# A change to a kernel

A Trainium2 kernel in raw Bass. Each change is traced through the code before it is run; then its result is given, and at the end why.

## The inputs

From the reference program:

~~~python
kernel_name = 'mk_prb_d2_jaxref_r8_7497d0'
~~~

The reference program's inputs, by name, type and shape:

~~~text
L0_attn_x: float32 [1, 2048, 128]
L0_attn_wq: float32 [1024, 128]
L0_attn_w_kv_down: float32 [64, 128]
L0_attn_w_k_up: float32 [1024, 64]
L0_attn_w_v_up: float32 [1024, 64]
L0_attn_wo: float32 [128, 1024]
L0_ffn_weight: float32 [128, 128]
L0_ffn_ln_gamma: float32 [128]
L0_ffn_ln_beta: float32 [128]
L1_attn_q_weight: float32 [128, 16, 8]
L1_attn_v_weight: float32 [128, 16, 8]
L1_attn_out_w: float32 [128, 128]
L1_attn_out_b: float32 [128]
L1_ffn_cn_w1: float32 [128, 128]
L1_ffn_cn_b1: float32 [128]
L1_ffn_cn_w2: float32 [128, 64]
L1_ffn_cn_b2: float32 [64]
L1_ffn_cn_w3: float32 [64, 32]
L1_ffn_cn_b3: float32 [32]
L1_ffn_cn_w4: float32 [32, 1]
L1_ffn_cn_b4: float32 [1]
L1_ffn_gc_w1: float32 [128, 64]
L1_ffn_gc_b1: float32 [64]
L1_ffn_gc_w2: float32 [64, 32]
L1_ffn_gc_b2: float32 [32]
L1_ffn_gc_w3: float32 [32, 1]
L1_ffn_gc_b3: float32 [1]
L1_ffn_adaptive_range: float32 [1]
~~~

## The kernel

This version passes the check below. Parts that the changes do not touch are left out, as marked.

~~~python
from contextlib import ExitStack
import concourse.bass as bass
from concourse import mybir
F32 = mybir.dt.float32
BF16 = mybir.dt.bfloat16
F16 = mybir.dt.float16
I32 = mybir.dt.int32
ALU = mybir.AluOpType
ACT = mybir.ActivationFunctionType
AX = mybir.AxisListType
P = 128
S = 2048
D = 128
H = 16
HD = 64
L = 64
PAIRS = H // 2
CH = 512
NCH = S // CH
NT = S // P
UNITS = sum((4 * c + 4) // 2 for c in range(NCH))
LAG = 3
WORK_BANKS = 3
HIGH_LAG = 2
WB = P + HD
WCOLS = PAIRS * WB
# ... lines 27 to 31 left out
LCOLS = 2 * L + 2
LOW = L + 2
TWIST_SIGNS = (1.0, -1.0, -1.0, 1.0)
# ... lines 35 to 40 stand in the diff
MAXES = len(PIECES)
PER_SLOT = 2
AHEAD = 13
ROPES = 2 * NCH
# ... lines 45 to 56 left out
    first, second, last = [], [], []
# ... lines 58 to 81 left out
PROLOGUE = [("rope", r) for r in range(2 * ROPES)]
for _p in range(AHEAD * PER_SLOT):
    PROLOGUE += [("max", _p)] + ([("mrow", CHUNK_MAXED[_p])] if _p in CHUNK_MAXED else [])
BODY = plan(range(START, SLOTS + START), 0, True)
LAST = plan(range(START, SLOTS + START), 0, False)
BEFORE = len(PROLOGUE) + len(in_order(plan(range(START), 0, True)))
FIRST = (len(in_order(BODY)) - BEFORE) % WORK_BANKS
# ... lines 89 to 94 stand in the diff
    with ExitStack() as ctx:
        def sb(name, shape, dt=F32):
            return ctx.enter_context(nc.sbuf_tensor(name, shape, dt))
        def ps(name, shape):
            return ctx.enter_context(nc.psum_tensor(name, shape, F32))
        def sem(name):
            return ctx.enter_context(nc.semaphore(name))
        ST = ps("ST", [P, 3, CH])
        WK = ps("WK", [P, WORK_BANKS, CH])
        OO = ps("OO", [P, 2, CH])
        OU, RS = OO[:, 0, :], OO[:, 1, :]
        X = sb("X", [P, NT, D])
        XN = sb("XN", [P, NT, D])
        ACC = sb("ACC", [P, NT, D])
        XNT = sb("XNT", [P, S])
        XH = sb("XH", [P, S], F16)
        XL = sb("XL", [P, S], F16)
        LT = sb("LT", [P, S], F16)
        LS = sb("LS", [P, NT, LCOLS], F16)
        COS = sb("COS", [P, S])
        SIN = sb("SIN", [P, S])
        WQH = sb("WQH", [P, WCOLS + WB], F16)
        WQL = sb("WQL", [P, WCOLS + WB], F16)
        WKH = sb("WKH", [P, WCOLS + WB], F16)
        WKL = sb("WKL", [P, WCOLS + WB], F16)
        GGH = sb("GGH", [P, PAIRS * D], F16)
        GGL = sb("GGL", [P, PAIRS * D], BF16)
        MA = sb("MA", [P, mats.shape[1]])
        CO = sb("CO", [P, cols.shape[1]])
        RW = sb("RW", [1, rows.shape[1]])
        QS = sb("QS", [P, 2, S], F16)
        QM = sb("QM", [HD + 1, 2, S], F16)
        KK = sb("KK", [P, 2, S], F16)
        KL = sb("KL", [HD + 1, 2, S], F16)
        SG = sb("SG", [P, 4, S], F16)
        PR = sb("PR", [P, PBUF, 2, CH])
        PL = sb("PL", [P, PBUF, 2, CH], F16)
        ON = sb("ON", [P, NT, 2, L])
        OTH = sb("OTH", [P, 2, CH], F16)
        OTL = sb("OTL", [P, 2, CH], F16)
        RL = sb("RL", [P, 2, 4])
        MP = sb("MP", [P, NT, 4])
        NM = sb("NM", [P, NT])
        MT = sb("MT", [4, 2, P], F16)
        ST6 = sb("ST6", [P, NT, 6])
        MV = sb("MV", [P, NT, 2])
        SD = sb("SD", [P, NT])
# ... lines 142 to 150 stand in the diff
        MK = sb("MK", [P, 2, P], BF16)
        EPSC = sb("EPSC", [P, 2])
        WT = sb("WT", [P, 2 * D])
        M1 = sb("M1", [P, 2, D])
        RAW = PR[:, :, :, :].rearrange("p b j n -> p (b j n)")
        WQ = RAW[:, 0:WCOLS]
        WKU = RAW[:, WCOLS:2 * WCOLS]
        WV = ON[0:HD, 0:H // 2, :, :].rearrange("p t j l -> p (t j) l")
        WO = PL[0:HD, :, :, :].bitcast(F32).rearrange("p b j n -> p (b j n)").rearrange("p (h m) -> p h m", h=H)
        Z = XN
        ZT = XNT
        RB = XN[:, :, :].rearrange("p (b t) d -> p b (t d)", b=RB_BUFS)
        RB0 = ACC[:, :, :].rearrange("p (b t) d -> p b (t d)", b=RB_BUFS)
        TW = SG[:, 0:2, :].bitcast(F32).rearrange("p a n -> p (a n)")
        H1 = PR[:, :, 0, :]
        H2 = PR[:, 0:2, 1, :]
        S0 = XN[:, :, :].rearrange("p (c t) d -> p c (t d)", c=NCH)
# ... lines 168 to 174 stand in the diff
        NB = (WK[:, 0, :], WK[:, 1, :], OU, RS)
# ... lines 176 to 200 stand in the diff
        rope_product, rope_swapped = sem("rope_product"), sem("rope_swapped")
        high_ready, low_ready = sem("high_ready"), sem("low_ready")
# ... lines 203 to 211 left out
        rl_ready, acc_ready = sem("rl_ready"), sem("acc_ready")
        x1_stats, x1_std, x1n, x1t, x1t_copied = (sem("x1_stats"), sem("x1_std"), sem("x1n"), sem("x1t"),
                                                  sem("x1t_copied"))
        m1_ready, m1_copied = sem("m1_ready"), sem("m1_copied")
# ... lines 216 to 222 left out
        def first_block(w):
            return w[:, 0:WB]
# ... lines 225 to 228 left out
        def bank_read(kind, a, e, i, back=0):
            if kind == "rope":
                return rope_product, i * (2 * ROPES) + ((e // 2 - back) * (2 * ROPES) + a + 1)
# ... lines 232 to 234 left out
                return mt_copied, i * (2 * NCH) + ((e - 2 * back) * NCH + a + 1)
            chunks = (e // 2 - back) * NCH + a + 1
# ... lines 237 to 253 stand in the diff
                sp.wait_ge(low_ready, i * (2 * NCH) + (n + NCH))
                if pair_:
                    sp.wait_ge(scores_ready, 2 * (i * SLOTS + (slot + 1) * UNITS))
                for at, of in STACKS[slot]:
                    sp.dma_start(QS[at:at + HD // 2, slot, :], SG[of:of + HD // 2, 0, :]).then_inc(stacked[slot], 16)
                    sp.dma_start(QS[HD + at:HD + at + HD // 2, slot, :], SG[of:of + HD // 2, 1, :]).then_inc(stacked[slot], 16)
            def stack_k(slot, i, pair_):
                n = pair_ * (2 * NCH)
                sp.wait_ge(high_ready, i * (2 * NCH) + (n + 2 * NCH))
                for at, of in STACKS[slot]:
                    sp.dma_start(KK[at:at + HD // 2, slot, :], SG[of:of + HD // 2, 2, :]).then_inc(stacked[slot], 16)
                    sp.dma_start(KK[HD + at:HD + at + HD // 2, slot, :], SG[of:of + HD // 2, 2, :]).then_inc(stacked[slot], 16)
                    sp.dma_start(QM[at:at + HD // 2, slot, :], SG[of:of + HD // 2, 0, :]).then_inc(stacked_low[slot], 16)
# ... lines 267 to 306 left out
            for c in range(NCH):
                sp.wait_ge(y_done, c + 1)
                sp.dma_start(out.rearrange("(t p) d -> p t d", p=P)[:, 4 * c:4 * c + 4, :],
                             X[:, 4 * c:4 * c + 4, :]).then_inc(stored, 16)
            sp.wait_ge(stored, 16 * NCH)
        @block.tensor
        def _(pe):
            def tile_T(src_tile, c, copied, n):
                bank = B4[c]
# ... lines 316 to 340 stand in the diff
                    if h % 8 == 0:
                        pe.wait_ge(zt_copied, h // 8 + 1)
                    q0, n = h % 2 * L, h // 2
                    mm = pe.matmul(GG_BANKS[n // 4][q0:q0 + L, n % 4 * D:(n % 4 + 1) * D], WV[:, h, :], WO[:, h, :],
                                   start=True, stop=True, skip_group_check=True)
# ... lines 346 to 352 stand in the diff
                    for t in range(4):
                        mm = pe.transpose(ZT_BANKS[c][:, t * P:(t + 1) * P], Z[:, 4 * c + t, :], mat(IDENT))
                    mm.then_inc(zt_ready, 1)
            def ffn(c):
                pe.wait_ge(wf_ready, 1)
                pe.wait_ge(gg_used, 2)
                pe.wait_ge(z_ready, 1)
                if c >= 2:
                    pe.wait_ge(acc_ready, c - 1)
                for t in range(4):
                    mm = pe.matmul(FFN_BANKS[c][:, t * P:(t + 1) * P],
# ... lines 364 to 366 left out
            def rope(kind, c, n, block_, swapped=0):
                bank = WK[:, bank_of(n), :]
                cs = slice(c * CH, (c + 1) * CH)
                def w(t):
                    at = block_ * WB + swapped * HD
                    return t[:, at:at + P] if isinstance(block_, int) else t[:, bass.ds(at, P)]
                if kind == 0:
                    pe.matmul(bank, w(WQH), XH[:, cs], start=True, stop=False)
                    pe.matmul(bank, w(WQH), XL[:, cs], start=False, stop=False)
                    mm = pe.matmul(bank, w(WQL), XH[:, cs], start=False, stop=True)
                else:
                    pe.matmul(bank, w(WKH), LT[:, cs], start=True, stop=False)
                    mm = pe.matmul(bank, w(WKL), LT[:, cs], start=False, stop=True)
                mm.then_inc(rope_ready, 1)
# ... lines 381 to 444 left out
            def pair(i, slots, more, before=None):
# ... lines 446 to 469 left out
                for w, (first, second, last) in slots.items():
# ... lines 471 to 489 left out
                    for use in last:
                        work(*use)
            pe.wait_ge(const_ready, 1)
            for n, (kind, a) in enumerate(PROLOGUE):
                if n >= WORK_BANKS:
# ... lines 495 to 518 stand in the diff
                        pe.sem_inc(unit_summed, PBUF)
                        pe.wait_ge(stacked_low[0], STACKED // 2)
                        pe.wait_ge(kl_ready, 1)
                    if SCORES_AFTER <= a < SCORES_AFTER + LAG:
# ... lines 523 to 525 left out
                            pe.wait_ge(mrow_stacked[c % 2], 16)
                        scores(g, 0, 0)
# ... lines 528 to 534 stand in the diff
            pair(PAIRS - 1, LAST, False)
            pe.wait_ge(normed, H * NCH)
            pe.wait_ge(probs_ready, 2 * H * UNITS)
            pe.wait_ge(acc_ready, PAIRS * NCH + NCH)
            def layer_1(n):
                cs = slice(n % NCH * CH, (n % NCH + 1) * CH)
# ... lines 541 to 546 left out
            def layer_2(cyc, p):
                pe.wait_ge(h1_ready, cyc * NCH + 2 * p + 2)
                for j in range(2):
                    mm = pe.matmul(NB[2 * p][64 * j:64 * j + 64, :], mat(CW2, P, 64), H1[:, 2 * p + j, :],
# ... lines 551 to 623 left out
        def _(v):
            chain = [0]
            def link(ins):
                chain[0] += 1
                ins.then_inc(dve, 1)
                v.wait_ge(dve, chain[0])
# ... lines 630 to 717 stand in the diff
                    v.wait_ge(gg_high, q + 1)
                    v.scalar_tensor_tensor(out=GGL[:, at], in0=GG_BANKS[q], scalar=SC[:, 6:7], in1=GGH[:, at],
                                           op0=ALU.mult, op1=ALU.subtract).then_inc(gg_used, 1)
            def add_ffn(c):
                if c == 0:
                    v.wait_ge(low_ready, 2 * NCH)
                v.wait_ge(ffn_ready, c + 1)
                v.scalar_tensor_tensor(out=ACC[:, 4 * c:4 * c + 4, :].rearrange("p t d -> p (t d)"),
                                       in0=FFN_BANKS[c], scalar=SC[:, 5:6],
# ... lines 727 to 733 stand in the diff
                v.tensor_reduce(MP[:, t, k // CH:k // CH + 1], WK[:, bank_of(n), 0:w], AX.X, ALU.max)\
                    .then_inc(piece_done, 1)
            def best_of(c, i, e):
                v.wait_ge(piece_done, (i * (2 * MAXES) + e * MAXES) + max(p for p, d in CHUNK_MAXED.items() if d == c) + 1)
                v.tensor_reduce(NM[:, 4 * c:4 * c + 4], MP[:, 4 * c:4 * c + 4, 0:c + 1], AX.X, ALU.max)\
# ... lines 739 to 794 left out
            def stats(c):
# ... lines 796 to 799 left out
                for t in range(4 * c, 4 * c + 4):
                    last = v.bn_aggr(MV[:, t, :], ST6[:, t, :])
                last.then_inc(x1_stats, 1)
            def pair(i, slots, more):
                for w, (first, second, last) in slots.items():
# ... lines 805 to 809 left out
                    works(last, i)
                    for kind, c, e, _ in first:
                        if kind == "out" and e == 1 and not more and c < NCH - 1:
                            stats(c)
# ... lines 814 to 831 stand in the diff
                        best_of(CHUNK_MAXED[a], 0, 0)
                    if a in between:
# ... lines 834 to 839 stand in the diff
                    mrow_copy(a, n, a)
# ... lines 841 to 847 left out
            for t in range(NT):
                v.tensor_scalar(XN[:, t, :], ACC[:, t, :], MV[:, t, 0:1], RD[:, t:t + 1],
                                ALU.subtract, ALU.mult).then_inc(x1n, 1)
# ... lines 851 to 863 left out
            for cyc in range(CYCLES):
                for c in range(NCH):
# ... lines 866 to 872 left out
                    last = v.tensor_scalar(TW[:, cs], TW[:, cs], TC[:, 1:2], None, ALU.mult)
                link(last)
                for c in range(NCH):
                    cs = slice(c * CH, (c + 1) * CH)
                    v.wait_ge(th_ready, cyc * NCH + c + 1)
                    prod = v.tensor_tensor(TH[:, c, :], TH[:, c, :], TW[:, cs], ALU.mult)
                    if cyc < CYCLES - 1:
                        link(prod)
                        v.tensor_tensor(COS[:, cs], S0[:, c, :], TH[:, c, :], ALU.add).then_inc(cn_out, 1)
                    else:
                        prod.then_inc(cn_out, 1)
            for c in range(NCH):
                v.wait_ge(y_ready, c + 1)
                v.tensor_tensor(X[:, 4 * c:4 * c + 4, :].rearrange("p t d -> p (t d)"),
                                ACC[:, 4 * c:4 * c + 4, :].rearrange("p t d -> p (t d)"),
# ... lines 888 to 908 stand in the diff
                act.activation(SG[:, 2 * kind, c * CH:(c + 1) * CH], rb[:, k % RB_BUFS, :], ACT.Copy).then_inc(high_ready, 1)
            def probs(g, units):
                c, k0 = UNIT[g % UNITS]
                act.wait_ge(unit_summed, units + g + 1)
                for j in range(2):
                    n0 = max(0, k0 + j - 4 * c) * P
                    act.wait_ge(scores_ready, 2 * (units + g) + j + 1)
                    act.activation(PR[:, g % PBUF, j, n0:CH], ST[:, scores_bank(g - LAG, j), n0:CH], ACT.Exp,
                                   scale=SC[:, 0:1]).then_inc(probs_ready, 1)
            def turn_highs(c, n, done):
                act.wait_ge(turned, done)
                act.wait_ge(acc_ready, done + (NCH - 2))
                act.activation(OTH[:, c % 2, :], WK[:, bank_of(n), :], ACT.Copy).then_inc(turn_high, 1)
            def pair(i, slots, more):
                for w, (first, second, last) in slots.items():
                    if more and rope_of_slot(w, HIGH_LAG):
# ... lines 925 to 929 left out
                        high(k, i * ROPES + (pairs * ROPES + k))
# ... lines 931 to 933 left out
                    if w + LAG < SLOTS or more:
# ... lines 935 to 954 stand in the diff
                act.activation(GGH[:, q * CH:(q + 1) * CH], GG_BANKS[q], ACT.Copy, scale=SC[:, 6:7]).then_inc(gg_high, 1)
# ... lines 956 to 963 left out
            act.activation(SD[:, :], MV[:, :, 1], ACT.Sqrt, bias=EPSC[:, 0:1]).then_inc(x1_std, 1)
# ... lines 965 to 971 left out
            for cyc in range(CYCLES):
# ... lines 973 to 992 left out
                for c in range(NCH):
# ... lines 994 to 996 left out
                    act.activation(TH[:, c, :], NB[c], ACT.Tanh, bias=TC[:, 10:11], scale=0.5).then_inc(th_ready, 1)
        @block.gpsimd
# ... lines 999 to 1012 stand in the diff
            def low(k, n, rb=RB):
                part, cs = rotated(k)
                pool.wait_ge(high_ready, n + 1)
                pool.tensor_tensor(SG[:, part + 1, cs], rb[:, k % RB_BUFS, :], SG[:, part, cs], ALU.subtract)\
# ... lines 1017 to 1041 stand in the diff
                for j in range(2):
                    n0 = max(0, k0 + j - 4 * c) * P
                    pool.wait_ge(probs_ready, 2 * (units + g) + j + 1)
                    pool.tensor_tensor(PL[:, b, j, n0:CH], PR[:, b, j, n0:CH], PH[:, b, j, n0:CH], ALU.subtract)\
# ... lines 1046 to 1059 left out
def causal(transposed):
    import numpy as np
    m = np.triu(np.full((P, P), NEG, np.float32), 1)
    return m.T if transposed else m
# ... lines 1064 to 1069 left out
def kernel(**inputs):
# ... lines 1071 to 1078 left out
    def wide(a):
        a = a if a.ndim == 2 else a[None, :]
        full = np.zeros((P, D), np.float32)
        full[:a.shape[0], :a.shape[1]] = a
        return full
    q1, v1 = (g[f"L1_attn_{n}_weight"].reshape(D, D) for n in "qv")
# ... lines 1085 to 1092 stand in the diff
    vecs = [g[c + "b1"], np.tile(g[c + "b2"], 2), np.tile(g[c + "b3"], 4), np.broadcast_to(g[c + "b4"], (P,)),
            g[z + "b1"], g[z + "b2"], np.broadcast_to(g[z + "b3"], (P,)),
            np.broadcast_to(g["L1_ffn_adaptive_range"], (P,)), np.repeat(TWIST_SIGNS, P // 4),
            g["L0_ffn_ln_gamma"], g["L0_ffn_ln_beta"]]
    cols = np.zeros((P, len(vecs)), np.float32)
    for n, vec in enumerate(vecs):
# ... lines 1099 to 1101 left out
    arrays = dict(
        x=g["L0_attn_x"][0], wqT=interleaved(wq), wkT=interleaved(wk),
        wv=g["L0_attn_w_v_up"], woT=g["L0_attn_wo"].T, mats=np.concatenate([wide(m) for m in mats], 1),
        cols=cols, rows=np.concatenate([g["L1_attn_out_b"], np.ones(P, np.float32)])[None, :],
# ... lines 1106 to 1114 left out
~~~

## The check

Each version is built for the chip and then run in the instruction-level simulator with its race detector on. The run must end, and the outputs must be finite and agree with the reference within bounds. A version can fail by a data race, a semaphore race, a deadlock, NaN or inf, wrong values, a read of memory that it has not written, or a refusal by the build. The simulator fills memory that was never written with NaN and refuses most reads of bytes that still belong to an earlier tile. The race detector takes semaphore waits and drains, with what follows from them, as order. Queue order serves between TensorE's matmuls and transposes, except in the row-tile case below; on another engine it does not order a compute instruction's write after an earlier compute instruction's read, whatever the distance. It also counts as data races, when nothing orders them, two engines on one PSUM bank and 32-partition quadrant, reads included; two matmuls from different row tiles of one tiling mode into one bank and quadrant; and two Pool instructions in which different Q7 cores both read or both write the same 16 partitions, the cores being counted from each operand's start partition. A wait on an engine's compute instruction covers its earlier compute instructions. Most reads of SBUF or PSUM bytes last written under another tensor's name are refused, padding included.

## Change 1, to the kernel above

~~~diff
--- before.py
+++ after.py
@@ -35,6 +35,8 @@
 NEG = -1.0e30
 LN_EPS, FFN_EPS, EPS, QB = 1e-5, 1e-3, 1e-5, 128.0
 CYCLES = 3
+EARLY_MATS = 4
+Z_BEFORE = 8
 UNIT = [(c, k) for c in range(NCH) for k in range(0, 4 * c + 4, 2)]
 CHUNK_END = {u: c for u, (c, k) in enumerate(UNIT) if k == 4 * c + 2}
 PIECES = [(t, k, min(CH, (t + 1) * P - k)) for t in range(NT) for k in range(0, (t + 1) * P, CH)]
@@ -89,6 +91,7 @@
 PEELED = plan(range(START), FIRST + len(PROLOGUE), True)
 FFN_AFTER = (13, 15, 17, 19)
 SCORES_AFTER = 21
+COUPLING_AFTER = (20, 21, 23)
 PIECES_BEFORE = (START + AHEAD) * PER_SLOT
 ROWS_BEFORE = sum(kind == "mrow" for kind, *_ in PROLOGUE + in_order(PEELED))
 def build(nc, x, wqT, wkT, wv, woT, mats, cols, rows, cosT, sinT, out):
@@ -142,9 +145,16 @@
         RD = sb("RD", [P, NT])
         RD2 = sb("RD2", [P, NT])
         AM = sb("AM", [P, 6])
+        AMX = sb("AMX", [P, 2])
+        DG = sb("DG", [3, 2, 3])
         AMG = sb("AMG", [P, 6])
         EX = sb("EX", [P, 6])
         IV = sb("IV", [P, 6])
+        ONES = sb("ONES", [P, P])
+        NR = sb("NR", [P, NT])
+        WDH = sb("WDH", [P, P], F16)
+        WDL = sb("WDL", [P, P], F16)
+        IDH = sb("IDH", [P, P], F16)
         SC = sb("SC", [P, 8])
         TC = sb("TC", [P, 16])
         IDB = sb("IDB", [P, P], BF16)
@@ -168,7 +178,8 @@
         H3 = PR[:, 2, 1, :]
         TH = PL[:, :, :, :].bitcast(F32).rearrange("p b j n -> p b (j n)")
         B4 = (ST[:, 0, :], ST[:, 1, :], ST[:, 2, :], WK[:, 2, :])
-        LATS_BANKS = (OU, RS)
+        LAT_BANKS = (ST[:, 0, :], ST[:, 1, :], ST[:, 2, :], RS)
+        LATS_BANKS = tuple(bank.bitcast(F16) for bank in (OU, RS))
         GG_BANKS = (ST[:, 0, :], ST[:, 1, :])
         ZT_BANKS = (ST[:, 0, :], ST[:, 1, :], RS, ST[:, 2, :])
         FFN_BANKS = (OU, RS, OU, RS)
@@ -176,25 +187,29 @@
         PH = PR[:, :, :, :].bitcast(BF16).rearrange("p b j (n two) -> p b j n two", two=2)[:, :, :, :, 1]
         def mat(n, rows_=P, cols_=D):
             return MA[0:rows_, n * D:n * D + cols_]
-        (IDENT, WD2, W_FFN, MASK_QK, MASK_KQ, Q1, Q1T, V1, WO1T, BLK,
+        (IDENT, WD2, MASK_QK, MASK_KQ, W_FFN, Q1, Q1T, V1, WO1T, BLK,
          CW1, CW2, CW3, CW4, GW1, GW2, GW3) = range(17)
         (C_B1, C_B2, C_B3, C_B4, G_B1, G_B2, G_B3, AR, SIGN, GAMMA, BETA) = range(11)
-        x_in, w_in, m_in = sem("x_in"), sem("w_in"), sem("m_in")
+        x_in, w_in = [sem(f"x_in{c}") for c in range(NCH)], sem("w_in")
+        m_in, rest_in = sem("m_in"), sem("rest_in")
         t_in, g_in = sem("t_in"), sem("g_in")
         dve = sem("dve_chain")
         pool = sem("pool_chain")
         var_ready, std_ready = sem("var_ready"), sem("std_ready")
         xn_ready, xnt_ready, xt_copied = sem("xn_ready"), sem("xnt_ready"), sem("xt_copied")
-        split_ready, am_ready, amg_ready = sem("split_ready"), sem("am_ready"), sem("amg_ready")
-        iv_ready, wd_ready, w0_high, w0_ready = sem("iv_ready"), sem("wd_ready"), sem("w0_high"), sem("w0_ready")
+        split_ready, am_ready = sem("split_ready"), sem("am_ready")
+        am_turned, dg_ready, am_spread = sem("am_turned"), sem("dg_ready"), sem("am_spread")
+        rd_ready, var2_ready, std2_ready = sem("rd_ready"), sem("var2_ready"), sem("std2_ready")
+        iv_ready, wd_scaled, wd_high = sem("iv_ready"), sem("wd_scaled"), sem("wd_high")
+        wd_ready, w0_high, w0_ready = sem("wd_ready"), sem("w0_high"), sem("w0_ready")
         latt_ready, latt_high, latt_used = sem("latt_ready"), sem("latt_high"), sem("latt_used")
-        lats_ready, lats_high, lats_used = sem("lats_ready"), sem("lats_high"), sem("lats_used")
+        lats_ready, lats_used = sem("lats_ready"), sem("lats_used")
         gg_ready, gg_scale, gg_high, gg_used = sem("gg_ready"), sem("gg_scale"), sem("gg_high"), sem("gg_used")
         w_scaled, w_high, w_low = sem("w_scaled"), sem("w_high"), sem("w_low")
         const_ready, kl_ready = sem("const_ready"), sem("kl_ready")
         rd2_ready, z_scaled = sem("rd2_ready"), sem("z_scaled")
         z_ready, zt_ready, zt_copied = sem("z_ready"), sem("zt_ready"), sem("zt_copied")
-        zmax_ready, zmaxg_ready, wf_ready = sem("zmax_ready"), sem("zmaxg_ready"), sem("wf_ready")
+        z_scale, z_clipped, wf_ready = sem("z_scale"), sem("z_clipped"), sem("wf_ready")
         ffn_ready = sem("ffn_ready")
         rope_ready, max_ready, mrow_ready = sem("rope_ready"), sem("max_ready"), sem("mrow_ready")
         turned, out_ready = sem("turned"), sem("out_ready")
@@ -237,17 +252,20 @@
             return (turn_low, i * NCH + chunks) if kind == "turn" else (acc_ready, i * NCH + (chunks + NCH))
         @block.sync
         def _(sp):
-            sp.dma_start(X[:, :, :], x.rearrange("(t p) d -> p t d", p=P)).then_inc(x_in, 16)
-            sp.dma_start(MA[:, :], mats).then_inc(m_in, 16)
-            sp.dma_start(CO[:, :], cols).then_inc(m_in, 16)
-            sp.dma_start(RW[:, :], rows).then_inc(m_in, 16)
+            for c in range(NCH):
+                sp.dma_start(X[:, 4 * c:4 * c + 4, :], x.rearrange("(t p) d -> p t d", p=P)[:, 4 * c:4 * c + 4, :])\
+                    .then_inc(x_in[c], 16)
+            sp.dma_start(MA[:, 0:EARLY_MATS * D], mats[:, 0:EARLY_MATS * D]).then_inc(m_in, 16)
             sp.dma_start(WQ[:, :], wqT).then_inc(w_in, 16)
             for half in range(2):
                 sp.dma_start(WKU[half * L:half * L + L, :], wkT).then_inc(w_in, 16)
             sp.dma_start(COS[:, :], cosT).then_inc(t_in, 16)
             sp.dma_start(SIN[:, :], sinT).then_inc(t_in, 16)
+            sp.dma_start(CO[:, :], cols).then_inc(rest_in, 16)
+            sp.dma_start(RW[:, :], rows).then_inc(rest_in, 16)
             sp.dma_start(WV[:, :, :], wv.rearrange("(h d) l -> d h l", d=HD)).then_inc(g_in, 16)
             sp.dma_start(WO[:, :, :], woT.rearrange("(h d) m -> d h m", d=HD)).then_inc(g_in, 16)
+            sp.dma_start(MA[:, EARLY_MATS * D:], mats[:, EARLY_MATS * D:]).then_inc(rest_in, 16)
             def stack_q(slot, i, pair_):
                 n = pair_ * (2 * NCH)
                 sp.wait_ge(high_ready, i * (2 * NCH) + (n + NCH))
@@ -316,25 +334,47 @@
                 for t in range(4):
                     mm = pe.transpose(bank[:, t * P:(t + 1) * P], src_tile(4 * c + t), mat(IDENT))
                 mm.then_inc(n, 1)
-            pe.wait_ge(m_in, 48)
+            pe.wait_ge(m_in, 16)
             for c in range(NCH):
                 pe.wait_ge(xn_ready, 4 * c + 4)
                 tile_T(lambda t: XN[:, t, :], c, None, xnt_ready)
-            pe.matmul(RS[:, 0:D], mat(V1), mat(Q1), start=True, stop=True).then_inc(m1_ready, 1)
-            pe.wait_ge(wd_ready, 1)
-            for c in range(NCH):
-                pe.wait_ge(xt_copied, c + 1)
-                pe.matmul(B4[c], WT[:, 0:P], XNT[:, c * CH:(c + 1) * CH], start=True, stop=True).then_inc(latt_ready, 1)
-            pe.wait_ge(m1_copied, 1)
-            pe.matmul(RS[:, 0:D], M1[:, 0, :], mat(WO1T), start=True, stop=True).then_inc(m1_ready, 1)
+            def turn_maxima(k, n):
+                pe.wait_ge(am_ready, k + 1)
+                pe.transpose(OU[0:n, 0:P], AM[:, 3 * k:3 * k + n], mat(IDENT)).then_inc(am_turned, 1)
+            def spread_maxima(k, n):
+                pe.wait_ge(dg_ready, k + 1)
+                mm = pe.matmul(OU[:, P:P + n], ONES[0:n, :], DG[0:n, k, 0:n], start=True, stop=True,
+                               skip_group_check=True)
+                if k:
+                    mm = pe.matmul(OU[:, P + n:P + n + 1], ONES[:, :], AM[:, 5:6], start=True, stop=True,
+                                   skip_group_check=True)
+                mm.then_inc(am_spread, 1)
+            turn_maxima(0, 3)
+            spread_maxima(0, 3)
+            def latent(c):
+                pe.wait_ge(wd_ready, 1)
+                pe.wait_ge(split_ready, c + 1)
+                cs = slice(c * CH, (c + 1) * CH)
+                pe.matmul(LAT_BANKS[c], WDH[:, :], XH[:, cs], start=True, stop=False)
+                pe.matmul(LAT_BANKS[c], WDH[:, :], XL[:, cs], start=False, stop=False)
+                pe.matmul(LAT_BANKS[c], WDL[:, :], XH[:, cs], start=False, stop=True).then_inc(latt_ready, 1)
             def latent_by_token():
-                pe.wait_ge(m1_copied, 3)
+                pe.wait_ge(latt_used, NCH)
                 for g in range(2):
                     for t in range(8):
-                        mm = pe.matmul(LATS_BANKS[g][:, t * L:(t + 1) * L],
-                                       XNT[:, (8 * g + t) * P:(8 * g + t + 1) * P], WT[:, 0:L],
-                                       start=True, stop=True, skip_group_check=True)
+                        mm = pe.transpose(LATS_BANKS[g][:, t * P:(t + 1) * P], LT[:, (8 * g + t) * P:(8 * g + t + 1) * P],
+                                          IDH[:, :])
                     mm.then_inc(lats_ready, 1)
+            def coupling(k):
+                if k == 0:
+                    pe.wait_ge(rest_in, 48)
+                    pe.wait_ge(gg_used, 2)
+                    pe.wait_ge(acc_ready, NCH)
+                    pe.matmul(RS[:, 0:D], mat(V1), mat(Q1), start=True, stop=True).then_inc(m1_ready, 1)
+                else:
+                    pe.wait_ge(m1_copied, k)
+                    lhs, rhs = ((M1[:, 0, :], mat(WO1T)), (mat(Q1T), M1[:, 1, :]))[k - 1]
+                    pe.matmul(RS[:, 0:D], lhs, rhs, start=True, stop=True).then_inc(m1_ready, 1)
             def latent_to_model():
                 pe.wait_ge(g_in, 32)
                 for h in range(H):
@@ -346,7 +386,7 @@
                     if h % 8 == 7:
                         mm.then_inc(gg_ready, 1)
             def ffn_transposes():
-                pe.wait_ge(z_scaled, 1)
+                pe.wait_ge(z_scaled, NT)
                 pe.wait_ge(lats_used, 2)
                 pe.wait_ge(latt_used, NCH)
                 for c in range(NCH):
@@ -495,24 +535,31 @@
                     was, b = PROLOGUE[n - WORK_BANKS]
                     pe.wait_ge({"rope": rope_product, "max": piece_done, "mrow": mt_copied}[was], b + 1)
                 if kind == "rope":
-                    if n == 0:
-                        pe.wait_ge(w0_ready, 2)
+                    kind_, c = divmod(a // 2, NCH)
+                    pe.wait_ge(w0_ready, kind_ + 1)
                     if bank_of(n + FIRST) == 2:
-                        pe.wait_ge(latt_used, NCH)
-                    pe.wait_ge(split_ready, a // 2 % NCH + 1)
-                    rope(a // (2 * NCH), a // 2 % NCH, n + FIRST, 0, a % 2)
-                    if a == NCH:
-                        pe.wait_ge(m1_copied, 2)
-                        pe.matmul(RS[:, 0:D], mat(Q1T), M1[:, 1, :], start=True, stop=True).then_inc(m1_ready, 1)
-                    if a == 2 * NCH - 1:
+                        pe.wait_ge(xt_copied, NCH)
+                    if kind_:
+                        pe.wait_ge(latt_used, c + 1)
+                    else:
+                        pe.wait_ge(split_ready, c + 1)
+                    rope(kind_, c, n + FIRST, 0, a % 2)
+                    if not kind_ and a % 2:
+                        latent(c)
+                    if a == 2 * ROPES - 1:
                         latent_by_token()
-                    if a == 2 * ROPES - 1:
                         ffn_transposes()
                         latent_to_model()
                 elif kind == "max":
                     if a == 0:
                         pe.wait_ge(stacked[0], STACKED)
                     max_piece(a, n + FIRST, 0)
+                    if a == 0:
+                        turn_maxima(1, 2)
+                    if a == 1:
+                        spread_maxima(1, 2)
+                    if a in COUPLING_AFTER:
+                        coupling(COUPLING_AFTER.index(a))
                     if a in FFN_AFTER:
                         ffn(FFN_AFTER.index(a))
                     if a == SCORES_AFTER:
@@ -528,7 +575,7 @@
                         scores(g, 1, 0)
                 else:
                     mrow(a, n + FIRST, 0, 0)
-            pe.wait_ge(acc_ready, NCH)
+            pe.wait_ge(m1_copied, 3)
             pair(0, PEELED, True, before=[(kind, a, 0) for kind, a in PROLOGUE])
             with pe.Fori(0, PAIRS - 1) as i:
                 pair(i, BODY, True)
@@ -630,88 +677,109 @@
             v.memset(EPSC[:, 0:1], LN_EPS)
             v.memset(EPSC[:, 1:2], FFN_EPS)
             v.memset(LS[:, :, L:LOW], 1.0)
+            v.memset(ONES[:, :], 1.0)
             for w in (WQH, WQL, WKH, WKL):
                 v.memset(w[:, WCOLS:WCOLS + WB], 0.0)
             link(v.memset(AM[:, :], 0.0))
-            v.wait_ge(x_in, 16)
-            for t in range(NT):
-                last = v.bn_stats(ST6[:, t, :], X[:, t, :])
-            link(last)
-            for t in range(NT):
-                last = v.bn_aggr(MV[:, t, :], ST6[:, t, :])
-            last.then_inc(var_ready, 1)
-            v.wait_ge(std_ready, 1)
-            link(v.reciprocal(RD[:, :], SD[:, :]))
-            for t in range(NT):
-                v.tensor_scalar(XN[:, t, :], X[:, t, :], MV[:, t, 0:1], RD[:, t:t + 1],
-                                ALU.subtract, ALU.mult).then_inc(xn_ready, 1)
+            def reciprocal_std(c):
+                ts = slice(4 * c, 4 * c + 4)
+                v.wait_ge(std_ready, c + 1)
+                link(v.reciprocal(RD[:, ts], SD[:, ts]))
+                v.scalar_tensor_tensor(out=NR[:, ts], in0=MV[:, ts, 0], scalar=-1.0, in1=RD[:, ts],
+                                       op0=ALU.mult, op1=ALU.mult).then_inc(rd_ready, 1)
+            for c in range(NCH):
+                v.wait_ge(x_in[c], 16)
+                for t in range(4 * c, 4 * c + 4):
+                    last = v.bn_stats(ST6[:, t, :], X[:, t, :])
+                link(last)
+                for t in range(4 * c, 4 * c + 4):
+                    last = v.bn_aggr(MV[:, t, :], ST6[:, t, :])
+                last.then_inc(var_ready, 1)
+                if c:
+                    reciprocal_std(c - 1)
+            reciprocal_std(NCH - 1)
             link(v.tensor_tensor(RD2[:, :], MV[:, :, 1], RD[:, :], ALU.mult))
-            v.tensor_tensor(RD2[:, :], RD2[:, :], RD[:, :], ALU.mult).then_inc(var_ready, 1)
-            v.wait_ge(m_in, 48)
+            v.tensor_tensor(RD2[:, :], RD2[:, :], RD[:, :], ALU.mult).then_inc(var2_ready, 1)
+            v.wait_ge(m_in, 16)
             v.tensor_reduce(AM[:, 1:2], mat(WD2), AX.X, ALU.max, apply_absolute_value=True)
+            v.tensor_copy(IDH[:, :], mat(IDENT))
+            v.tensor_copy(IDB[:, :], mat(IDENT))
+            v.tensor_copy(MK[:, 0, :], mat(MASK_QK))
+            v.tensor_copy(MK[:, 1, :], mat(MASK_KQ)).then_inc(const_ready, 1)
+            def split(c):
+                cs = slice(c * CH, (c + 1) * CH)
+                v.wait_ge(xt_copied, c + 1)
+                v.tensor_tensor(XL[:, cs], XNT[:, cs], XH[:, cs], ALU.subtract).then_inc(split_ready, 1)
+            split(0)
+            v.wait_ge(std2_ready, 1)
+            v.reciprocal(RD2[:, :], SD[:, :]).then_inc(rd2_ready, 1)
             v.wait_ge(w_in, 48)
             v.tensor_reduce(AM[:, 0:1], WQ[:, :], AX.X, ALU.max, apply_absolute_value=True)
             v.tensor_reduce(AM[:, 2:3], WKU[:, :], AX.X, ALU.max, apply_absolute_value=True).then_inc(am_ready, 1)
-            v.wait_ge(std_ready, 2)
-            v.reciprocal(RD2[:, :], SD[:, :]).then_inc(rd2_ready, 1)
-            v.tensor_copy(IDB[:, :], mat(IDENT))
-            v.tensor_copy(MK[:, 0, :], mat(MASK_QK))
-            v.tensor_copy(MK[:, 1, :], mat(MASK_KQ)).then_inc(const_ready, 1)
+            def maxima(k, n):
+                v.wait_ge(am_turned, k + 1)
+                link(v.tensor_reduce(AMX[0:n, k:k + 1], OU[0:n, 0:P], AX.X, ALU.max))
+                v.tensor_scalar(DG[0:n, k, 0:n], MA[0:n, 0:n], AMX[0:n, k:k + 1], None, ALU.mult).then_inc(dg_ready, 1)
             def powers_of_two(a, b):
-                link(v.tensor_scalar(AMG[:, a:b], AMG[:, a:b], 1e-30, None, ALU.max))
                 link(v.tensor_scalar(EX[:, a:b].bitcast(I32), AMG[:, a:b].bitcast(I32), 0x7F800000, None,
                                      ALU.bitwise_and))
                 return v.reciprocal(IV[:, a:b], EX[:, a:b])
-            v.wait_ge(amg_ready, 1)
+            maxima(0, 3)
+            split(1)
+            v.wait_ge(am_spread, 1)
+            link(v.tensor_scalar(AMG[:, 0:3], OU[:, P:P + 3], 1e-30, None, ALU.max))
             powers_of_two(0, 3).then_inc(iv_ready, 1)
             v.wait_ge(iv_ready, 1)
-            v.tensor_scalar(WT[:, 0:P], mat(WD2), IV[:, 1:2], None, ALU.mult).then_inc(wd_ready, 1)
-            v.wait_ge(m1_ready, 1)
-            v.tensor_tensor(M1[:, 0, :], RS[:, 0:D], mat(BLK), ALU.mult).then_inc(m1_copied, 1)
-            for c in range(NCH):
-                cs = slice(c * CH, (c + 1) * CH)
-                v.wait_ge(xt_copied, c + 1)
-                v.tensor_tensor(XL[:, cs], XNT[:, cs], XH[:, cs], ALU.subtract).then_inc(split_ready, 1)
-            for k, (raw, hi, lo) in enumerate(((WQ, WQH, WQL), (WKU, WKH, WKL))):
+            v.tensor_scalar(WT[:, 0:P], mat(WD2), IV[:, 1:2], None, ALU.mult).then_inc(wd_scaled, 1)
+            split(2)
+            def first_low(k):
+                raw, hi, lo = ((WQ, WQH, WQL), (WKU, WKH, WKL))[k]
                 v.wait_ge(w0_high, k + 1)
                 v.scalar_tensor_tensor(out=first_block(lo), in0=first_block(raw), scalar=IV[:, 2 * k:2 * k + 1],
                                        in1=first_block(hi), op0=ALU.mult, op1=ALU.subtract).then_inc(w0_ready, 1)
-            for c in range(NCH):
+            first_low(0)
+            v.wait_ge(wd_high, 1)
+            v.tensor_tensor(WDL[:, :], WT[:, 0:P], WDH[:, :], ALU.subtract).then_inc(wd_ready, 1)
+            split(3)
+            first_low(1)
+            def latent_low(c):
                 cs = slice(c * CH, (c + 1) * CH)
                 v.wait_ge(latt_high, c + 1)
-                v.tensor_tensor(LT[L:P, cs], B4[c][L:P, :], LT[L:P, cs], ALU.subtract).then_inc(latt_used, 1)
-            v.wait_ge(m1_ready, 2)
-            v.tensor_copy(M1[:, 1, :], RS[:, 0:D]).then_inc(m1_copied, 1)
-            link(v.tensor_scalar(SC[:, 1:2], EX[:, 0:1], EX[:, 1:2], HD ** -0.5, ALU.mult, ALU.mult))
-            v.tensor_scalar(SC[:, 0:1], SC[:, 1:2], EX[:, 2:3], None, ALU.mult)
-            def z_part_1():
+                v.tensor_tensor(LT[L:P, cs], LAT_BANKS[c][L:P, :], LT[L:P, cs], ALU.subtract).then_inc(latt_used, 1)
+            def coupling(k):
+                v.wait_ge(m1_ready, k + 1)
+                if k == 0:
+                    v.tensor_tensor(M1[:, 0, :], RS[:, 0:D], mat(BLK), ALU.mult).then_inc(m1_copied, 1)
+                else:
+                    v.tensor_copy(M1[:, 2 - k, :], RS[:, 0:D]).then_inc(m1_copied, 1)
+            def other_maxima():
                 v.wait_ge(zt_copied, NCH)
-                v.tensor_reduce(AM[:, 0:1], ZT[:, :], AX.X, ALU.max, apply_absolute_value=True)\
-                    .then_inc(zmax_ready, 1)
-            def z_part_2():
-                v.wait_ge(zmaxg_ready, 1)
-                link(v.reciprocal(SC[:, 2:3], AMG[:, 0:1]))
-                link(v.tensor_scalar(SC[:, 2:3], SC[:, 2:3], QB, None, ALU.mult))
-                link(v.tensor_scalar(ZT[:, :], ZT[:, :], SC[:, 2:3], QB - EPS, ALU.mult, ALU.min))
-                v.tensor_scalar(ZT[:, :], ZT[:, :], EPS - QB, None, ALU.max).then_inc(z_ready, 1)
-            def other_weights():
-                v.wait_ge(g_in, 32)
-                v.tensor_reduce(AM[0:HD, 3:4], WV[:, :, :], AX.XY, ALU.max, apply_absolute_value=True)
-                v.tensor_reduce(AM[0:HD, 4:5], WO[:, :, :], AX.XY, ALU.max, apply_absolute_value=True)
+                v.tensor_reduce(AM[:, 3:4], ZT[:, :], AX.X, ALU.max, apply_absolute_value=True)
+                for q in range(2):
+                    v.wait_ge(gg_ready, q + 1)
+                    last = v.tensor_reduce(AMX[:, q:q + 1], GG_BANKS[q], AX.X, ALU.max, apply_absolute_value=True)
+                link(last)
+                v.tensor_reduce(AM[:, 4:5], AMX[:, 0:2], AX.X, ALU.max)
+                v.wait_ge(rest_in, 48)
                 v.tensor_reduce(AM[:, 5:6], mat(W_FFN), AX.X, ALU.add, apply_absolute_value=True).then_inc(am_ready, 1)
             def scales():
-                v.wait_ge(amg_ready, 3)
-                link(powers_of_two(3, 5))
-                v.tensor_scalar(SC[:, 6:7], IV[:, 3:4], IV[:, 4:5], None, ALU.mult).then_inc(gg_scale, 1)
+                v.wait_ge(am_spread, 2)
+                link(v.tensor_scalar(AMG[:, 3:6], OU[:, P:P + 3], 1e-30, None, ALU.max))
+                link(powers_of_two(4, 5))
+                link(v.tensor_scalar(SC[:, 6:7], IV[:, 4:5], 1.0, None, ALU.mult))
+                v.reciprocal(SC[:, 2:3], AMG[:, 3:4]).then_inc(gg_scale, 1)
                 v.wait_ge(gg_scale, 1)
-                link(v.tensor_scalar(SC[:, 7:8], EX[:, 1:2], EX[:, 3:4], EX[:, 4:5], ALU.mult, ALU.mult))
+                v.tensor_scalar(SC[:, 2:3], SC[:, 2:3], QB, None, ALU.mult).then_inc(z_scale, 1)
+                v.tensor_scalar(SC[:, 7:8], EX[:, 1:2], EX[:, 4:5], None, ALU.mult)
+                link(v.tensor_scalar(SC[:, 1:2], EX[:, 0:1], EX[:, 1:2], HD ** -0.5, ALU.mult, ALU.mult))
+                v.tensor_scalar(SC[:, 0:1], SC[:, 1:2], EX[:, 2:3], None, ALU.mult)
                 link(v.tensor_scalar(SC[:, 3:4], AMG[:, 5:6], 1.0 / (D * D), None, ALU.mult))
                 link(v.tensor_scalar(SC[:, 4:5], SC[:, 3:4], EPS, None, ALU.add))
                 link(v.reciprocal(SC[:, 4:5], SC[:, 4:5]))
                 link(v.tensor_scalar(WT[:, P:2 * P], mat(W_FFN), SC[:, 4:5], 1.0, ALU.mult, ALU.min))
                 link(v.tensor_scalar(WT[:, P:2 * P], WT[:, P:2 * P], -1.0, 12582912.0, ALU.max, ALU.add))
                 v.tensor_scalar(WT[:, P:2 * P], WT[:, P:2 * P], -12582912.0, None, ALU.add).then_inc(wf_ready, 1)
-                link(v.tensor_scalar(SC[:, 5:6], AMG[:, 0:1], SC[:, 3:4], 1.0 / QB, ALU.mult, ALU.mult))
+                link(v.tensor_scalar(SC[:, 5:6], AMG[:, 3:4], SC[:, 3:4], 1.0 / QB, ALU.mult, ALU.mult))
             def gg_lows():
                 for q in range(2):
                     at = slice(q * CH, (q + 1) * CH)
@@ -727,7 +795,7 @@
                                        in1=X[:, 4 * c:4 * c + 4, :].rearrange("p t d -> p (t d)"),
                                        op0=ALU.mult, op1=ALU.add).then_inc(acc_ready, 1)
             v.wait_ge(t_in, 32)
-            between = {2: z_part_2, 5: scales, 9: gg_lows}
+            between = {0: lambda: maxima(1, 2), 1: scales, 5: gg_lows}
             def max_of(p, n, h):
                 t, k, w = PIECES[p]
                 v.wait_ge(max_ready, h * MAXES + p + 1)
@@ -814,18 +882,10 @@
             for n, (kind, a) in enumerate(PROLOGUE, FIRST):
                 if kind == "rope":
                     rotate(a // 2, a, a % 2, bank_of(n), a // 2, RB0)
-                    if a == NCH + 1:
-                        v.wait_ge(m1_ready, 3)
-                        v.tensor_copy(M1[:, 0, :], RS[:, 0:D]).then_inc(m1_copied, 1)
+                    if a < 2 * NCH and a % 2:
+                        latent_low(a // 2)
                     if a == 2 * ROPES - 1:
-                        other_weights()
-                        z_part_1()
-                    if a == 3 * NCH - 1:
-                        for g in range(2):
-                            v.wait_ge(lats_high, g + 1)
-                            v.tensor_tensor(LS[:, 8 * g:8 * g + 8, LOW:LOW + L],
-                                            LATS_BANKS[g][:, :].rearrange("p (t l) -> p t l", l=L),
-                                            LS[:, 8 * g:8 * g + 8, 0:L], ALU.subtract).then_inc(lats_used, 1)
+                        other_maxima()
                 elif kind == "max":
                     max_of(a, n, 0)
                     if CHUNK_MAXED.get(a):
@@ -834,6 +894,8 @@
                         between[a]()
                     if a - 2 in FFN_AFTER:
                         add_ffn(FFN_AFTER.index(a - 2))
+                    if a - 1 in COUPLING_AFTER:
+                        coupling(COUPLING_AFTER.index(a - 1))
                 else:
                     if a == 2:
                         v.wait_ge(mrow_stacked[0], 16)
@@ -888,21 +950,48 @@
                                 B4[c], ALU.add).then_inc(y_done, 1)
         @block.scalar
         def _(act):
-            act.wait_ge(var_ready, 1)
-            act.activation(SD[:, :], MV[:, :, 1], ACT.Sqrt, bias=EPSC[:, 0:1]).then_inc(std_ready, 1)
-            act.wait_ge(var_ready, 2)
-            act.activation(SD[:, :], RD2[:, :], ACT.Sqrt, bias=EPSC[:, 1:2]).then_inc(std_ready, 1)
-            for c in range(NCH):
+            def standard(c):
+                ts = slice(4 * c, 4 * c + 4)
+                act.wait_ge(var_ready, c + 1)
+                act.activation(SD[:, ts], MV[:, ts, 1], ACT.Sqrt, bias=EPSC[:, 0:1]).then_inc(std_ready, 1)
+            def normalised(c):
+                act.wait_ge(rd_ready, c + 1)
+                for t in range(4 * c, 4 * c + 4):
+                    act.activation(XN[:, t, :], X[:, t, :], ACT.Identity, bias=NR[:, t:t + 1], scale=RD[:, t:t + 1])\
+                        .then_inc(xn_ready, 1)
+            def transposed_copies(c):
                 act.wait_ge(xnt_ready, c + 1)
                 act.activation(XNT[:, c * CH:(c + 1) * CH], B4[c], ACT.Copy)
                 act.activation(XH[:, c * CH:(c + 1) * CH], B4[c], ACT.Copy).then_inc(xt_copied, 1)
+            def ffn_normalised(a, b):
+                act.wait_ge(rd2_ready, 1)
+                act.wait_ge(xnt_ready, NCH)
+                for t in range(a, b):
+                    act.activation(Z[:, t, :], XN[:, t, :], ACT.Copy, scale=RD2[:, t:t + 1]).then_inc(z_scaled, 1)
+            standard(0)
+            standard(1)
+            normalised(0)
+            standard(2)
+            normalised(1)
+            standard(3)
+            transposed_copies(0)
+            normalised(2)
+            transposed_copies(1)
+            normalised(3)
+            act.wait_ge(var2_ready, 1)
+            act.wait_ge(rd_ready, NCH)
+            act.activation(SD[:, :], RD2[:, :], ACT.Sqrt, bias=EPSC[:, 1:2]).then_inc(std2_ready, 1)
+            transposed_copies(2)
+            transposed_copies(3)
+            ffn_normalised(0, Z_BEFORE)
             act.wait_ge(iv_ready, 1)
-            for k, (raw, hi) in enumerate(((WQ, WQH), (WKU, WKH))):
-                act.activation(first_block(hi), first_block(raw), ACT.Copy, scale=IV[:, 2 * k:2 * k + 1])\
-                    .then_inc(w0_high, 1)
-            for c in range(NCH):
+            act.activation(first_block(WQH), first_block(WQ), ACT.Copy, scale=IV[:, 0:1]).then_inc(w0_high, 1)
+            act.wait_ge(wd_scaled, 1)
+            act.activation(WDH[:, :], WT[:, 0:P], ACT.Copy).then_inc(wd_high, 1)
+            act.activation(first_block(WKH), first_block(WKU), ACT.Copy, scale=IV[:, 2:3]).then_inc(w0_high, 1)
+            def latent_high(c):
                 act.wait_ge(latt_ready, c + 1)
-                act.activation(LT[:, c * CH:(c + 1) * CH], B4[c], ACT.Copy).then_inc(latt_high, 1)
+                act.activation(LT[:, c * CH:(c + 1) * CH], LAT_BANKS[c], ACT.Copy).then_inc(latt_high, 1)
             def high(k, n, rb=RB):
                 kind, c = divmod(k, NCH)
                 act.wait_ge(rope_product, n * 2 + 2)
@@ -935,20 +1024,22 @@
                         probs(w + LAG, i * SLOTS)
             for k in range(2 * NCH):
                 high(k, k, RB0)
-                if k == NCH:
-                    for g in range(2):
-                        act.wait_ge(lats_ready, g + 1)
-                        act.activation(LS[:, 8 * g:8 * g + 8, 0:L],
-                                       LATS_BANKS[g][:, :].rearrange("p (t l) -> p t l", l=L), ACT.Copy)\
-                            .then_inc(lats_high, 1)
-            act.wait_ge(split_ready, NCH)
+                if k < NCH:
+                    latent_high(k)
+                if k == 0:
+                    ffn_normalised(Z_BEFORE, NT)
+            for g in range(2):
+                act.wait_ge(lats_ready, g + 1)
+                tiles = LATS_BANKS[g][:, :].rearrange("p (t n) -> p t n", n=P)
+                act.activation(LS[:, 8 * g:8 * g + 8, 0:L], tiles[:, :, 0:L], ACT.Copy)
+                act.activation(LS[:, 8 * g:8 * g + 8, LOW:LOW + L], tiles[:, :, L:P], ACT.Copy).then_inc(lats_used, 1)
+            act.wait_ge(rest_in, 48)
             for c in range(NCH):
                 act.wait_ge(zt_ready, c + 1)
                 act.activation(ZT[:, c * CH:(c + 1) * CH], ZT_BANKS[c], ACT.Identity, bias=CO[:, BETA:BETA + 1],
                                scale=CO[:, GAMMA:GAMMA + 1]).then_inc(zt_copied, 1)
             for k, (raw, hi) in enumerate(((WQ, WQH), (WKU, WKH))):
-                act.wait_ge(w_scaled, k + 1)
-                act.activation(hi[:, WB:WCOLS], raw[:, WB:WCOLS], ACT.Copy).then_inc(w_high, 1)
+                act.activation(hi[:, WB:WCOLS], raw[:, WB:WCOLS], ACT.Copy, scale=IV[:, 2 * k:2 * k + 1]).then_inc(w_high, 1)
             act.wait_ge(gg_scale, 1)
             for q in range(2):
                 act.wait_ge(gg_ready, q + 1)
@@ -999,14 +1090,6 @@
         def _(pool):
             pool.memset(KL[HD:HD + 1, :, :], MSHIFT).then_inc(kl_ready, 1)
             pool.wait_ge(kl_ready, 1)
-            pool.wait_ge(am_ready, 1)
-            pool.partition_all_reduce(AMG[:, 0:3], AM[:, 0:3], P, bass.bass_isa.ReduceOp.max).then_inc(amg_ready, 1)
-            pool.wait_ge(amg_ready, 1)
-            pool.wait_ge(rd2_ready, 1)
-            pool.wait_ge(xnt_ready, NCH)
-            for t in range(NT):
-                last = pool.tensor_scalar(Z[:, t, :], XN[:, t, :], RD2[:, t:t + 1], None, ALU.mult)
-            last.then_inc(z_scaled, 1)
             def rotated(k):
                 kind, c = divmod(k, NCH)
                 return 2 * kind, slice(c * CH, (c + 1) * CH)
@@ -1017,25 +1100,16 @@
                     .then_inc(low_ready, 1)
             for k in range(2 * NCH):
                 low(k, k, RB0)
-            def scale_weights(k):
-                raw = (WQ, WKU)[k]
+            for k, (raw, hi, lo) in enumerate(((WQ, WQH, WQL), (WKU, WKH, WKL))):
+                pool.wait_ge(w_high, k + 1)
                 pool.tensor_scalar(raw[:, WB:WCOLS], raw[:, WB:WCOLS], IV[:, 2 * k:2 * k + 1], None, ALU.mult)\
                     .then_inc(w_scaled, 1)
-            pool.wait_ge(low_ready, 2 * NCH)
-            pool.wait_ge(am_ready, 2)
-            pool.partition_all_reduce(AMG[:, 3:5], AM[:, 3:5], P, bass.bass_isa.ReduceOp.max).then_inc(amg_ready, 1)
-            pool.partition_all_reduce(AMG[:, 5:6], AM[:, 5:6], P, bass.bass_isa.ReduceOp.add).then_inc(amg_ready, 1)
-            pool.wait_ge(amg_ready, 3)
-            scale_weights(0)
-            pool.wait_ge(w_scaled, 1)
-            pool.wait_ge(zmax_ready, 1)
-            pool.partition_all_reduce(AMG[:, 0:1], AM[:, 0:1], P, bass.bass_isa.ReduceOp.max)\
-                .then_inc(zmaxg_ready, 1)
-            pool.wait_ge(zmaxg_ready, 1)
-            scale_weights(1)
-            for k, (raw, hi, lo) in enumerate(((WQ, WQH, WQL), (WKU, WKH, WKL))):
-                pool.wait_ge(w_high, k + 1)
+                pool.wait_ge(w_scaled, k + 1)
                 pool.tensor_tensor(lo[:, WB:WCOLS], raw[:, WB:WCOLS], hi[:, WB:WCOLS], ALU.subtract).then_inc(w_low, 1)
+            pool.wait_ge(z_scale, 1)
+            pool.tensor_scalar(ZT[:, :], ZT[:, :], SC[:, 2:3], QB - EPS, ALU.mult, ALU.min).then_inc(z_clipped, 1)
+            pool.wait_ge(z_clipped, 1)
+            pool.tensor_scalar(ZT[:, :], ZT[:, :], EPS - QB, None, ALU.max).then_inc(z_ready, 1)
             def low_of(g, units):
                 c, k0 = UNIT[g % UNITS]
                 b = g % PBUF
@@ -1085,8 +1159,8 @@
     wd = g["L0_attn_w_kv_down"].T
     blocks = np.kron(np.eye(H, dtype=np.float32), np.full((D // H, D // H), (D // H) ** -0.5, np.float32))
     c, z = "L1_ffn_cn_", "L1_ffn_gc_"
-    mats = [np.eye(P, dtype=np.float32), np.concatenate([wd, wd], 1), g["L0_ffn_weight"],
-            causal(False), causal(True),
+    mats = [np.eye(P, dtype=np.float32), np.concatenate([wd, wd], 1), causal(False), causal(True),
+            g["L0_ffn_weight"],
             q1, q1.T, v1, g["L1_attn_out_w"].T, blocks,
             g[c + "w1"], g[c + "w2"], np.concatenate([g[c + "w3"]] * 2), np.broadcast_to(np.concatenate([g[c + "w4"]] * 4), (P, P)),
             g[z + "w1"], g[z + "w2"], np.broadcast_to(g[z + "w3"], (32, P))]
~~~

### Trace

**Step 1. Hunks, in order.**
- Constants: `EARLY_MATS = 4`, `Z_BEFORE = 8`, `COUPLING_AFTER = (20, 21, 23)`.
- Buffers: new `AMX, DG, ONES, NR, WDH, WDL, IDH`. `LAT_BANKS` is ST0–2 plus RS; `LATS_BANKS` becomes an F16 view of OU and RS. The order of `mats` changes.
- Semaphores: `x_in` per chunk, `rest_in`, `am_turned`, `dg_ready`, `am_spread`, `z_scale` and others replace the Pool reduce ones.
- SP: loads are split; late constants go under `rest_in` (three DMAs, 48).
- PE: maxima by transpose and ones-matmul in OU; the latent in fp16; latents by transpose; the coupling matmuls move to max pieces 20, 21, 23; `pair` waits on `m1_copied` 3.
- DVE: chunked statistics, splits, `latent_low`, `other_maxima`, `scales`, a new `between`, `coupling` at a-1.
- ACT: normalisation, `Z`, LS copies, scaled `w_high`.
- Pool: all-reduces are gone; it scales weights and clips ZT.
- Host: `mats` reordered to match.

**Step 2. Host order and loads.** Indices 0–3 are now IDENT, WD2, MASK_QK, MASK_KQ, and the host list is eye, wd pair, `causal(False)`, `causal(True)`, then the FFN weight. The early 512 columns hold exactly what `m_in` 16 guards. W_FFN, CO and RW sit behind `rest_in` 48, which `other_maxima`, ACT's ZT copy and PE's `coupling(0)` await. Consistent.

**Step 3. Start-up statistics: is there a cycle between DVE and ACT?** DVE sends var 1, var 2, then `reciprocal_std(0)` needs std 1; var 3, then std 2; var 4, then std 3; finally std 4. ACT runs `standard(0)`, `standard(1)`, `normalised(0)` (rd 1), `standard(2)` (var 3), `normalised(1)` (rd 2), `standard(3)` (var 4). Each is produced before it is needed. The NR product reads RD after a `link`, and MV behind `std_ready`, which ACT raises after `var_ready`. The whole-SD rewrite waits on `rd_ready` 4, hence after every reciprocal has read SD. `Z` overwrites XN only after `xnt_ready` 4.

**Step 4. First maxima.** PE transposes AM[:, 0:3] into OU[0:3, 0:128] after `am_ready` 1. DVE reduces to AMX[0:3, 0:1], links, and writes DG[0:3, 0, 0:3] from the identity corner. PE then writes OU[:, 128:131] after `dg_ready` 1, when DVE has finished with the bank. DVE reads it after `am_spread` 1. The three waits alternate the engines on OU, so no bank conflict appears. ONES and AM were set before a `link`, earlier on DVE than `am_ready`.

**Step 5. Latents.** `latent(c)` waits `split_ready` c+1, which follows `xt_copied` c+1, so ST[c] has been drained by ACT; c=3 goes to RS, unused until then. A rope in WK bank 2 waits `xt_copied` 4, covering B4[3]. For c=0: PE issues ropes 0 and 1, then `latent(0)`; DVE rotates a=0 and 1, and `latent_low(0)` waits `latt_high` 1; ACT runs `high(0)`, which needs rope_product 2, then `latent_high(0)`. That order closes. Kind 1 ropes wait `latt_used` c+1, all four of which DVE produces by a=7.

After rope 15, the fp16 transposes fill OU and RS: 8 × 128 halves are 2 KiB each, one bank. They wait `latt_used` 4, so RS and OU are free, DVE's AMG read being earlier. ACT copies both halves, and `lats_used` 2 gates `ffn_transposes`.

**Step 6. Does removing ACT's `split_ready` wait expose XNT?** ZT is XNT. ACT writes it after `zt_ready`, which PE raises after its own `split_ready` 4 waits. Order follows through PE.

**Step 7. Second maxima.** DVE `other_maxima` at rope 15 waits zt_copied 4, gg_ready 1 and 2, rest_in 48; after its rope 15 PE issues the transposes that ACT's zt_copied follows and the matmuls that raise gg_ready, and rest_in comes from SP's loads. PE's `turn_maxima(1, 2)` after max 0 waits am_ready 2; DVE at max 0 then runs `maxima(1, 2)`; PE runs `spread_maxima` after max 1, and DVE `scales` at max 1. Columns 128:130 carry the two maxima and 130 the sum, matching AMG[:, 3:6]. No cycle here, since max 0 and max 1 are issued before what DVE needs.

**Step 8. Pool weights.** ACT writes `hi` from raw with scale, raises `w_high`; Pool scales raw, waits its own `w_scaled`, subtracts. Raw lies in PR, which `probs` later overwrites. Pool's `z_ready` comes after `w_low`, `ffn(0)` waits `z_ready`, and PE's scores come later, so that write is ordered after Pool's read. SC[:, 0:1], now written in `scales` at max 1, precedes the first scores through `piece_done`.

**Step 9. FFN and coupling by hand, on PE.** After a prologue "max" a, PE runs `ffn` if a is 13, 15, 17 or 19, and `coupling` if a is 20, 21 or 23.
- a=13: `ffn(0)`. a=15: `ffn(1)`.
- a=17: `ffn(2)` waits acc_ready 1.
- a=19: `ffn(3)` waits acc_ready 2.
- a=20: `max_piece(20)`, then `coupling(0)`, with `pe.wait_ge(acc_ready, NCH)`, NCH = 2048 // 512 = 4.
- a=21: `max_piece(21)`, only after that wait.

On DVE, `if a - 2 in FFN_AFTER: add_ffn(...)` stands after `max_of(a, n, 0)`.
- a=15: `add_ffn(0)`, acc_ready 1. This serves `ffn(2)` at 17.
- a=17: `add_ffn(1)`, acc_ready 2. This serves `ffn(3)` at 19.
- a=19: `add_ffn(2)`, acc_ready 3.
- a=21: `max_of(21)`, then `add_ffn(3)`, acc_ready 4.

`max_of(21)` starts with `v.wait_ge(max_ready, h * MAXES + p + 1)`, that is max_ready 22.

**Step 10. Can acc_ready reach 4 before PE issues piece 21?** The prologue takes pieces in rising order, 0 to 25, so 20 and 21 both occur, and an mrow between them issues no piece. PE halts in `coupling(0)` with acc_ready at 3. The fourth increment follows `max_of(21)`, which needs the 22nd max_ready, from a matmul behind PE's halted wait. The other use of acc_ready counts from NCH upward with `(chunks + NCH)`, for attention outputs, which come in `pair`, after the prologue on PE. No other engine's printed prologue line raises it. The cycle stands: PE waits for DVE's `add_ffn(3)`, DVE waits for PE's `max_piece(21)`.

The old code waited for acc_ready NCH only before `pair`, after all 26 pieces, so it had no such cycle.

**Step 11. The remaining places.** M1 copies at DVE a=21, 22, 24 would follow `coupling(0..2)`, but are not reached. ZT clipping on Pool works in place with a wait between its two instructions. The new fp16 transposes have matching fp16 identity and output.

**Step 12. Weighing.** No race, unwritten read or illegal operand showed in the earlier steps. The stall at piece 20 depends on no timing: PE and DVE each wait in program order for the other's later instruction. The run is forecast to hang in the prologue, before any output is stored.

Verdict before the run: it deadlocks (chance of passing: 3 in 100).

### Result

The version deadlocked.

~~~text
DeadlockException: Deadlock detected!
simulate(): machine quiescent with 34 timeline(s) still parked — deadlock:
  core 0 I-104: parked on SemWait { wait: SyncWait { sync_type: semaphore, id: 168, ant_name: Some("mt_copied"), wait_mode: sem_ge_imm, wait_value: Some(3), wait_reg: None }, receive_overhead_ns: 0 }
  core 0 I-4834: parked on SemWait { wait: SyncWait { sync_type: semaphore, id: 154, ant_name: Some("max_ready"), wait_mode: sem_ge_imm, wait_value: Some(22), wait_reg: None }, receive_overhead_ns: 7 }
  core 0 I-541: parked on SemWait { wait: SyncWait { sync_type: semaphore, id: 179, ant_name: Some("acc_ready"), wait_mode: sem_ge_imm, wait_value: Some(4), wait_reg: None }, receive_overhead_ns: 29 }
[cut]
~~~

## Trying a fix

Steps 9 and 10 found this fault. I-541, parked on acc_ready 4, is likely PE in coupling(0); I-4834, parked on max_ready 22, is likely DVE in max_of(21). I-104's mt_copied 3 is likely a later victim. The wait protects RS, so the stages move instead.

~~~diff
--- before.py
+++ after.py
@@ -92,5 +92,5 @@
 FFN_AFTER = (13, 15, 17, 19)
 SCORES_AFTER = 21
-COUPLING_AFTER = (20, 21, 23)
+COUPLING_AFTER = (21, 22, 24)
 PIECES_BEFORE = (START + AHEAD) * PER_SLOT
 ROWS_BEFORE = sum(kind == "mrow" for kind, *_ in PROLOGUE + in_order(PEELED))
~~~

PE issues piece 21 before coupling(0) waits, so DVE can run max_of(21) and add_ffn(3) and raise acc_ready to 4. DVE copies then fall at 22, 23 and 25, each after a piece issued behind the matmul it needs; 25 is the last prologue piece, so m1_copied still reaches 3. RS keeps its wait. The remaining risk is a race or wrong value later on, which the early stall hid. Chance of passing: 77 in 100.

The patched version passed the check.

The pass confirms that the cycle between PE and DVE is gone and that no later fault was hidden behind it for the simulator; the patched version was not run on a chip. The patch cures the fault: the RS wait keeps its count. It gives up only the earlier start of the coupling stages, each now one piece later. Tying each parked instruction to its engine and call was a guess, marked as likely; the cut message names no engine.

## Why change 1 failed

Each engine goes through its stream in order, so a wait must not stand in front of work that its own count depends on. The rule is in the code's program order. The Trainium skill's guide to debugging hangs lists an unsatisfiable set of semaphore waits as a cause of hangs, so a chip would hang too (not run). Before the change, the place of the wait, behind the whole prologue on PE, protected these lines.

The trace in hindsight. Steps 9 and 10 decided it, and both hold. Recounted: `add_ffn` at a = 15, 17, 19 and 21; 26 pieces, 0 to 25; DVE couplings at a = 21, 22 and 24 in the failing version, and at 22, 23 and 25 in the patched version. Step 10's remark that nothing else raises the count in the prologue rested on printed lines only; the park short of it settles that. The closures about races in steps 3 to 8 concern code that the repair leaves alone, and the later pass bears them out for the simulator. No second fault was named.

To carry over. When a semaphore wait is moved earlier into an unrolled loop that two engines walk in step, count the increments available at that trip, and check that the missing one does not sit behind work the waiting engine has yet to issue.
